# A change to a kernel

A Trainium2 kernel in raw Bass. Each change is traced through the code before it is run; then its result is given, and at the end why.

## The inputs

From the reference program:

~~~python
kernel_name = 'mk_metaformer_d1_conv_nchw512_r2_cfd832'
~~~

The reference program's inputs, by name, type and shape:

~~~text
x: float32 [128, 256, 9, 9]
L0_conv_alpha: float32 [1]
L0_conv_sa_key_w: float32 [256, 1, 3, 3]
L0_conv_sa_key_bn: float32 [4, 256]
L0_conv_sa_att_w1: float32 [256, 16, 1, 1]
L0_conv_sa_att_bn: float32 [4, 256]
L0_conv_sa_att_w2: float32 [32, 8, 1, 1]
L0_conv_sa_att_b2: float32 [32]
L0_conv_se_key_w: float32 [81, 1, 9]
L0_conv_se_key_b: float32 [81]
L0_conv_se_att_w1: float32 [81, 162]
L0_conv_se_att_bn: float32 [4, 81]
L0_conv_se_att_w2: float32 [9, 81]
L0_conv_se_att_b2: float32 [9]
L0_conv_se_val_w: float32 [256, 1, 3, 3]
L0_conv_se_val_b: float32 [256]
L0_ffn_Wr: float32 [8, 256]
L0_ffn_br: float32 [8]
L0_ffn_W1: float32 [8, 256, 512]
L0_ffn_b1: float32 [8, 512]
L0_ffn_W2: float32 [8, 512, 256]
L0_ffn_b2: float32 [8, 256]
~~~

## The kernel

This version passes the check below. Parts that the changes do not touch are left out, as marked.

~~~python
import concourse.bass as bass
from concourse import mybir
from contextlib import ExitStack
BS, C, H, W = 128, 256, 9, 9
HW = H * W
HALVES = C // 128
PIX = 3
PIX_TURNS = HW // PIX
D = 9
EXPERTS, HID = 8, 512
BN_EPS, LN_C_EPS, LN_T_EPS = 1e-5, 1e-6, 1e-5
G = 4
GROUPS = BS // G
PAIRS = GROUPS // 2
TOK = G * HW
SUBS = 3
ROWS = SUBS * 128
TURNS = BS * HW // ROWS
KB = HID // 128
QUAD = 4
QUADS = C // QUAD
DEPTH = 4
CHUNK = 32
AUX = 4624
TAP_ROWS = 64 + 11
PIECE = 512
PIECES = EXPERTS * 4
WSCALE = 64.0
SLOTS = 256
REGION = BS * HW + SLOTS
MOST = (2 * BS * HW + EXPERTS * (SLOTS - 1)) // SLOTS
TILES = MOST + MOST % 2
BAND0, BAND1 = 132, 160
ZLEN = 264
BAND1_START = 96
CREDIT = 2
CREDITED = """k1_c k1_ev tr_c xt_c xb_c v_c ks_c pt_c e_c x1_c fin_c gel_c cv_p mb_p tq_p st_v0 st_v1
              st_v2 st_v3 lg_p raw_p msk_c t_c band_p w2_p xft_c lgr_c rl_p sent0 sent1 sent2 yst0 yst1 yo_c
              back_p""".split()
def metaformer_kernel(nc, x, taps, tap_bn, tap_rows, toeplitz_mask, ident, band_masks, rot_masks, zstrings,
                      key_bias, se_w1, se_bn, se_w2, sa_w1, sa_bn, sa_w2, sa_b2, alpha, router, router_bias,
                      lower, before, region_start, turn, ffn_w, ffn_b1, ffn_b2, out):
    fp32, fp16, bf16 = mybir.dt.float32, mybir.dt.float16, mybir.dt.bfloat16
    ALU, ACT, AX = mybir.AluOpType, mybir.ActivationFunctionType, mybir.AxisListType
    ctx = ExitStack()
    with ctx:
        def sb(name, shape, dt=fp32):
            return ctx.enter_context(nc.sbuf_tensor(name, shape, dt))
        def sem(name):
            return ctx.enter_context(nc.semaphore(name))
        def dram(name, shape):
            return nc.dram_tensor(name, shape, fp32, kind="Internal").ap()
# ... lines 53 to 56 left out
        ident_s = sb("ident_s", [128, 128])
# ... lines 58 to 80 left out
        def take(parts, *dims):
            n = 1
            for d in dims:
                n *= d
            a = pool_[0:parts, cursor[0]:cursor[0] + n]
            cursor[0] += n
            assert cursor[0] <= C * HW
            names = "abcde"[:len(dims)]
            if len(dims) > 1:
                a = a.rearrange(f"p ({' '.join(names)}) -> p {' '.join(names)}",
                                **{m: d for m, d in zip(names, dims)})
            return a
        aux = sb("aux", [128, AUX])
        aux_at = [0]
        def take_aux(parts, *dims, dt=fp32):
            n = 1
            for d in dims:
                n *= d
            words = n if dt != fp16 else n // 2
            a = aux[0:parts, aux_at[0]:aux_at[0] + words]
            aux_at[0] += words
            assert aux_at[0] <= AUX
            a = a if dt == fp32 else a.bitcast(dt)
            names = "abcde"[:len(dims)]
            if len(dims) > 1:
                a = a.rearrange(f"p ({' '.join(names)}) -> p {' '.join(names)}",
                                **{m: d for m, d in zip(names, dims)})
            return a
# ... lines 109 to 113 left out
        ps = ctx.enter_context(nc.psum_tensor("ps", [128, 8, 512], fp32))
# ... lines 115 to 147 left out
        cursor[0] = 0
        w_s = take(128, PIECES * PIECE).bitcast(fp16).rearrange("p (s n) -> p s n", s=2)
        b2_s = take(128, EXPERTS * C)
        stage_at = cursor[0]
        rin_s = take(128, 2, 2, C)
        yo_s = take(128, 2, 2, C)
        stage_s = pool_[:, stage_at:stage_at + 3 * PIECE].rearrange("p (a n) -> p a n", a=3)
        i32, u32 = mybir.dt.int32, mybir.dt.uint32
        pos_s = sb("pos_s", [128, TURNS * 6])
        wt_s = sb("wt_s", [128, TURNS * 6])
        idx_s = sb("idx_s", [128, SUBS, 6], u32)
        base_s = sb("base_s", [128, EXPERTS])
        til_s = sb("til_s", [128, 4, EXPERTS])
        tili_s = sb("tili_s", [128, 2, EXPERTS], i32)
        tabi_s = sb("tabi_s", [1, 2, TILES], i32)
        aux_at[0] = 0
        xf_s = take_aux(128, 3, SUBS, C)
        xs_s = [take_aux(128, HALVES, ROWS) for _ in range(2)]
        xs_at = stage_at + 3 * PIECE
        xs_s.append(pool_[:, xs_at:xs_at + HALVES * ROWS].rearrange("p (h t) -> p h t", h=HALVES))
        bs_s = take_aux(128, 3, SUBS, 10)
        pr_s = take_aux(128, SUBS, 4, EXPERTS)
        cmp_s = take_aux(128, SUBS, EXPERTS, 2, EXPERTS)
        hot_s = take_aux(128, SUBS, 3, EXPERTS)
        tot_s = take_aux(128, EXPERTS)
        at_s = take_aux(128, SUBS, EXPERTS)
        pick_s = take_aux(128, 4, 3, EXPERTS)
        aux_at[0] = 3 * SUBS * C
        tab_s = take_aux(1, 4, TILES)
        tcmp_s = take_aux(1, 2, TILES, EXPERTS)
        zero_s = take_aux(128, 2, C)
        aux_at[0] = 0
        xh_s = take_aux(128, 2, 2, HALVES * SLOTS, dt=fp16)
        hf_s = take_aux(128, KB * SLOTS)
        hh_s = take_aux(128, 2, 2, KB, SLOTS, dt=fp16)
        step_s = take_aux(128, 2, TURNS * 6)
        aux_at[0] = 0
        got_s = take_aux(128, 2, 6, C)
        mix_s = take_aux(128, SUBS, C)
        names = """tapc_c settle_g settle_v settle_p var_c root_c win_out w_in x_in0 x_in1 bn_c norm xn_out
                   k1_out0 k1_outm k1_out1 u_in0 u_in1 xp_c xb_c tr_c xt_c k1_c k1_ev tab_in mask_in tab_c xq_c rk_in0
                   rk_in1 mb_p mb_e0 mb_e1 tq_p pt_c cv_p v_c ks_c r1_c st_v0 st_v1 st_v2 st_v3 ch_d ch_g kq_in0
                   kq_in1 c_in0 c_in1 v_in0 v_in1 t_c se1_p a_c lg_p lgs_c ex_c ar_c arx_c raw_p msk_c sa1_p a2_c
                   l2_p l2m_c e_c band_p x1_c phase_a wst_in0 wst_in1 wst_in2 whi_c wlo_c b2_in rm_p rw_c xs_c
                   t1_p rl_p lgr_c var2_c ln_c rstd_c nmr_c probs_c ex2_c tot_c tri_p xft_c idx_c sent0 sent1
                   sent2 scat0 scat1 scat2 ends_c base_c pad_out tab_r rin0 rin1 tt_p xhi_c xlo_c h_p gel_c hhi_c
                   hlo_c w2_p yo_c yst0 yst1 idx2_c gat0 gat1 mx0_c mix_c back_p fin_c out_s""".split()
        S = {n: sem(n) for n in names}
        def by_pixel(buf):
            return buf[:, :].rearrange("b (c p) -> b p c", p=HW)
        x1_s = big[:, :].rearrange("p (h t) -> p h t", h=HALVES)
        W_IN = 16 * 19
        block = ctx.enter_context(nc.Block())
        @block.sync
        def _(sp):
            half = C * HW // 2
            for h in range(HALVES):
                sp.dma_start(big[:, h * half:(h + 1) * half], x[:, h * half:(h + 1) * half]).then_inc(S[f"x_in{h}"], 16)
            n = 0
            for dst, src in ((ident_s[:, :], ident), (band_s[:, :], band_masks), (rot_s[:, :], rot_masks),
                             (alpha_s[:, 0:1], alpha), (se_w1_s[:, :, :], se_w1), (se_w2_s[:, :], se_w2),
                             (se_bn_s[:, :], se_bn), (sa_w1_s[:, :, :, :], sa_w1), (sa_w2_s[:, :, :], sa_w2),
# ... lines 210 to 219 left out
            def load_bands(i, par):
                sp.wait_ge(S["k1_c"], i - 1 + CREDIT)
                src = u_d[bass.ds(i * PIX, PIX), :, :].rearrange("t c j -> c t j")
                sp.dma_start(u_s[:, par], src).then_inc(S[f"u_in{par}"], 16)
# ... lines 224 to 250 left out
            sp.wait_ge(S["k1_out1"], 16 * (QUADS // DEPTH))
            def load_pair(i, first=False):
                for par in range(2):
                    g = i * 2 + par
# ... lines 255 to 262 left out
                    for dst, src, come in ((kc_s, ks_d, "c_in"), (xc_s, xn_d, "c_in"), (kr_s, k1_d, "rk_in"),
                                           (xr_s, x, "rk_in")):
                        for h in range(HALVES):
                            sp.dma_start(dst[:, par, h],
                                         src[rows, h * 128 * HW:(h + 1) * 128 * HW]
                                         .rearrange("b (c p) -> c b p", p=HW)).then_inc(S[f"{come}{par}"], 16)
            load_pair(0, first=True)
            with sp.Fori(1, PAIRS) as i:
                load_pair(i)
            sp.wait_ge(S["x1_c"], GROUPS + CREDIT)
            sp.dma_start(b2_s, bass.AP(ffn_b2.tensor, 0, [[0, 128], [1, EXPERTS * C]])).then_inc(S["b2_in"], 16)
            def load_piece(n, slot):
                if not isinstance(n, int) or n >= 3:
                    sp.wait_ge(S["wlo_c"], n - 2)
                sp.dma_start(stage_s[:, slot:slot + 1, :],
                             ffn_w[bass.ds(n, 1), :, :].rearrange("n p c -> p n c")).then_inc(S[f"wst_in{slot}"], 16)
# ... lines 279 to 283 left out
            for n in range(TURNS, PIECES):
                load_piece(n, n % 3)
            sp.wait_ge(S["ends_c"], 1)
            for e in range(EXPERTS):
                first_free = sp.value_load(tili_s[0:1, 1, e:e + 1], min_val=e * REGION,
                                           max_val=(e + 1) * REGION - SLOTS)
                sp.dma_start(rows_d[bass.ds(first_free, SLOTS), :].rearrange("(s q) c -> q s c", q=128),
                             zero_s[:, :, :]).then_inc(S["pad_out"], 16)
            sp.dma_start(rows_d[EXPERTS * REGION:, :].rearrange("(s q) c -> q s c", q=128),
                         zero_s[:, :, :]).then_inc(S["pad_out"], 16)
            sp.wait_ge(S["pad_out"], 16 * (EXPERTS + 1))
            for k in range(3):
                sp.wait_ge(S[f"scat{k}"], 96 * (TURNS // 3))
            sp.wait_ge(S["base_c"], 1)
            sp.wait_ge(S["wlo_c"], PIECES)
            def load_rows(t, par):
                row = sp.value_load(tabi_s[0:1, 0, bass.ds(t, 1)], min_val=0, max_val=EXPERTS * REGION)
                sp.dma_start(rin_s[:, par], rows_d[bass.ds(row, SLOTS), :]
                             .rearrange("(s q) c -> q s c", q=128)).then_inc(S[f"rin{par}"], 16)
            def store_rows(t, par):
                sp.dma_start(y_d[bass.ds(t * SLOTS, SLOTS), :].rearrange("(s q) c -> q s c", q=128),
                             yo_s[:, par]).then_inc(S[f"yst{par}"], 16)
            load_rows(0, 0)
            load_rows(1, 1)
            for t in range(2):
                sp.wait_ge(S["tt_p"], t + 1)
                load_rows(t + 2, t)
            with sp.Fori(1, TILES // 2 - 1) as i:
                for par in range(2):
                    t = i * 2 + par
                    sp.wait_ge(S["tt_p"], t + 1)
                    load_rows(t + 2, par)
                    sp.wait_ge(S["yo_c"], t - 1 + CREDIT)
                    store_rows(t - 2, par)
            for t in range(TILES - 4, TILES):
                sp.wait_ge(S["yo_c"], t + 1 + CREDIT)
                store_rows(t, t % 2)
            for g in range(GROUPS):
                turns = -(-(g + 1) * TOK // ROWS)
                sp.wait_ge(S["fin_c"], turns + CREDIT)
                for h in range(HALVES):
                    sp.dma_start(out[g * G:(g + 1) * G, h * 128 * HW:(h + 1) * 128 * HW]
                                 .rearrange("b (c p) -> c b p", p=HW),
                                 x1_s[:, h, g * TOK:(g + 1) * TOK]
                                 .rearrange("c (b p) -> c b p", p=HW)).then_inc(S["out_s"], 16)
            sp.wait_ge(S["out_s"], 16 * HALVES * GROUPS)
        @block.tensor
        def _(pe):
            pe.wait_ge(S["w_in"], W_IN)
            def turn_pixels(i, par):
                pe.wait_ge(S["xp_c"], i + 1)
                pe.wait_ge(S["xt_c"], i - 1 + CREDIT)
                for k in range(PIX):
                    for h in range(HALVES):
                        at = (k % 2) * C + h * 128
                        last = nc.tensor.matmul(ps[:, 2 * par + k // 2, at:at + 128], xp_s[:, par, k, h * 128:(h + 1) * 128],
                                                ident_s[:, :], start=True, stop=True)
                last.then_inc(S["tr_c"], 1)
            def convolve_pixels(i, par, come):
                pe.wait_ge(S[f"u_in{par}"], 16 * come)
                pe.wait_ge(S["xt_c"], i + 1 + CREDIT)
                pe.wait_ge(S["k1_ev"], i - 1 + CREDIT)
                for k in range(PIX):
                    b, at = 4 + 2 * par + k // 2, (k % 2) * C
                    nc.tensor.matmul(ps[:, b, at:at + 132], xt_s[:, par, k, 0:128], u_s[:, par, k, 4:136],
                                     start=True, stop=False, skip_group_check=True)
                    last = nc.tensor.matmul(ps[:, b, at + 124:at + 256], xt_s[:, par, k, 128:256],
                                            u_s[:, par, k, 0:132], start=False, stop=True, skip_group_check=True)
                last.then_inc(S["k1_c"], 1)
# ... lines 353 to 360 left out
            def turn_quad(q, par):
                pe.wait_ge(S["xq_c"], q + 1)
                pe.wait_ge(S["pt_c"], q - 1 + CREDIT)
                for c in range(QUAD):
                    last = nc.tensor.matmul(ps[0:HW, 4 + par, c * BS:(c + 1) * BS], xq_s[:, par, c, :],
                                            ident_s[:, :], start=True, stop=True)
                last.then_inc(S["tq_p"], 1)
# ... lines 368 to 403 left out
            last.then_inc(S["rm_p"], 1)
            def keys(g, par, i, first=False):
                pe.wait_ge(S[f"kq_in{par}"], 32 * (i + 1))
                if not first:
                    pe.wait_ge(S["a_c"], 2 * g)
                for n in range(2):
                    for k in range(2):
                        last = nc.tensor.matmul(ps[0:HW, n, :], se_w1_s[:, k, :],
                                                kq_s[:, par, k, 2 * n:2 * n + 2, :].rearrange("p b j -> p (b j)"),
                                                start=k == 0, stop=k == 1)
                    last.then_inc(S["se1_p"], 1)
            def spatial_1(g, par, i):
                pe.wait_ge(S[f"c_in{par}"], 64 * (i + 1))
                pe.wait_ge(S["e_c"], g + CREDIT)
                for h in range(HALVES):
                    nc.tensor.matmul(ps[:, 2 + h, 0:TOK], sa_w1_s[:, h, 0, :],
                                     kc_s[:, par, h, :, :].rearrange("p b n -> p (b n)"), start=True, stop=False)
                    nc.tensor.matmul(ps[:, 2 + h, 0:TOK], sa_w1_s[:, h, 1, :],
                                     xc_s[:, par, h, :, :].rearrange("p b n -> p (b n)"),
                                     start=False, stop=True).then_inc(S["sa1_p"], 1)
            def spatial_2(g):
                for h in range(HALVES):
                    pe.wait_ge(S["a2_c"], g * 2 + h + 1)
                    nc.tensor.matmul(ps[:, 2 + h, 0:TOK], sa_w2_s[:, h, :], a2_s[:, h, :],
                                     start=True, stop=True).then_inc(S["l2_p"], 1)
            def tap_logits(g, par):
                pe.wait_ge(S["a_c"], 2 * g + 2)
                pe.wait_ge(S["a2_c"], 2 * g + 1)
                for j in range(G * 2):
                    last = nc.tensor.matmul(ps[:, 2, TOK + j * D:TOK + (j + 1) * D],
                                            a_s[:, par, j // 2, (j % 2) * 128:(j % 2 + 1) * 128],
                                            se_w2_s[:, :], start=True, stop=True)
                last.then_inc(S["lg_p"], 1)
            def unmasked(g, par, i):
                pe.wait_ge(S["arx_c"], i)
                for n in range(2):
                    pe.wait_ge(S["msk_c"], 2 * g - 1 + n + CREDIT)
                    for b in range(2):
                        for h in range(HALVES):
                            last = nc.tensor.transpose(ps[:, 5 - n, b * C + h * 128:b * C + (h + 1) * 128],
                                                       arx_s[:, par * 8 + (2 * n + b) * 2 + h, :], ident_s[:, :])
                    last.then_inc(S["raw_p"], 1)
            def band(g, par, i):
# ... lines 447 to 460 left out
                last.then_inc(S["band_p"], 1)
            def pe_turn(i, first=False, front=True, back=True, late=True):
                if front:
                    keys(2 * i, 0, i, first)
# ... lines 465 to 489 left out
            def token_rows(r, slot):
                pe.wait_ge(S["xs_c"], r + 1)
                if not isinstance(r, int) or r > 2:
                    pe.wait_ge(S["xft_c"], r - 2 + CREDIT)
                for s in range(SUBS):
                    for h in range(HALVES):
                        last = nc.tensor.transpose(
                            ps[:, 2 * slot + s // 2, (s % 2) * C + h * 128:(s % 2) * C + (h + 1) * 128],
                            xs_s[slot][:, h, s * 128:(s + 1) * 128], ident_s[:, :])
                last.then_inc(S["t1_p"], 1)
            def token_logits(r, slot):
                pe.wait_ge(S["lgr_c"], r + CREDIT)
                for s in range(SUBS):
                    for h in range(HALVES):
                        last = nc.tensor.matmul(ps[:, 6, s * EXPERTS:(s + 1) * EXPERTS],
                                                xs_s[slot][:, h, s * 128:(s + 1) * 128], router_s[:, h, :],
                                                start=h == 0, stop=h == 1)
                last.then_inc(S["rl_p"], 1)
            def places(r):
                pe.wait_ge(S["tot_c"], r + 1)
                nc.tensor.matmul(ps[:, 7, 0:EXPERTS], before_s[:, :], tot_s[:, :], start=True, stop=True)
                nc.tensor.matmul(ps[:, 7, EXPERTS:2 * EXPERTS], ones_s[:, :], tot_s[:, :],
                                 start=True, stop=True).then_inc(S["tri_p"], 1)
            token_rows(0, 0)
            token_rows(1, 1)
            token_logits(0, 0)
            with pe.Fori(0, TURNS // 3 - 1) as i:
                for k in range(3):
                    token_rows(i * 3 + k + 2, (k + 2) % 3)
                    token_logits(i * 3 + k + 1, (k + 1) % 3)
                    places(i * 3 + k)
            for r in range(TURNS - 3, TURNS):
                if r + 2 < TURNS:
                    token_rows(r + 2, (r + 2) % 3)
                if r + 1 < TURNS:
                    token_logits(r + 1, (r + 1) % 3)
                places(r)
            def turn_rows(t, par, come, first=False):
                pe.wait_ge(S[f"rin{par}"], 16 * come)
                if not first:
                    pe.wait_ge(S["xlo_c"], t - 1)
                for h in range(HALVES):
                    for s in range(2):
                        last = nc.tensor.transpose(ps[:, par, h * SLOTS + s * 128:h * SLOTS + (s + 1) * 128],
                                                   rin_s[:, par, s, h * 128:(h + 1) * 128], ident_s[:, :])
                last.then_inc(S["tt_p"], 1)
            def up(t, par, first=False):
                e = pe.value_load(tabi_s[0:1, 1, bass.ds(t, 1)], min_val=0, max_val=EXPERTS - 1)
                pe.wait_ge(S["xlo_c"], t + 1)
                if not first:
                    pe.wait_ge(S["gel_c"], 4 * (t - 1) + CREDIT)
                pe.sem_inc(S["settle_p"], 1)
                for j in range(KB):
                    o = ps[:, 2 + 2 * par + j // 2, (j % 2) * SLOTS:(j % 2 + 1) * SLOTS]
                    n = 0
                    for k in range(HALVES):
                        for a, b in ((0, 0), (0, 1), (1, 0)):
                            last = nc.tensor.matmul(o, w_s[:, a, bass.ds(e * (4 * PIECE) + (k * HID + j * 128), 128)],
                                                    xh_s[:, par, b, k * SLOTS:(k + 1) * SLOTS],
                                                    start=n == 0, stop=n == 5)
                            n += 1
                    last.then_inc(S["h_p"], 1)
            def down(t, par):
                e = pe.value_load(tabi_s[0:1, 1, bass.ds(t, 1)], min_val=0, max_val=EXPERTS - 1)
                pe.wait_ge(S["hlo_c"], t + 1)
                pe.wait_ge(S["yo_c"], t - 1 + CREDIT)
                for s in range(2):
                    n = 0
                    for j in range(KB):
                        for a, b in ((0, 0), (0, 1), (1, 0)):
                            last = nc.tensor.matmul(ps[:, 6 + par, s * C:(s + 1) * C],
                                                    hh_s[:, par, a, j, s * 128:(s + 1) * 128],
                                                    w_s[:, b, bass.ds(e * (4 * PIECE) + (2 * PIECE + j * C), C)],
                                                    start=n == 0, stop=n == 11)
                            n += 1
                last.then_inc(S["w2_p"], 1)
            pe.wait_ge(S["tab_r"], 1)
            pe.wait_ge(S["wlo_c"], PIECES)
            turn_rows(0, 0, 1, first=True)
            turn_rows(1, 1, 1, first=True)
            up(0, 0, first=True)
            with pe.Fori(0, TILES // 2 - 1) as i:
                for k in range(2):
                    t = i * 2 + 1 + k
                    turn_rows(t + 1, k, i + 2)
                    up(t, 1 - k)
                    down(t - 1, k)
            up(TILES - 1, 1)
            down(TILES - 2, 0)
            down(TILES - 1, 1)
            with pe.Fori(0, TURNS) as g:
                pe.wait_ge(S["mix_c"], g + 1)
                pe.wait_ge(S["fin_c"], g + CREDIT)
                for h in range(HALVES):
                    for s in range(SUBS):
                        last = nc.tensor.transpose(ps[:, h, s * 128:(s + 1) * 128], mix_s[:, s, h * 128:(h + 1) * 128],
                                                   ident_s[0:128, 0:128])
                last.then_inc(S["back_p"], 1)
        @block.vector
        def _(dve):
            done = {"before": 0, "links": 0, "roots": 0}
            def start(ins):
                done["links"] += 1
                ins.then_inc(S["ch_d"], 1)
            def settled():
                dve.wait_ge(S["ch_d"], done["before"] + done["links"])
            def link(ins):
                start(ins)
                settled()
            def inverse_root(var, eps, scale, dst):
                nc.vector.tensor_scalar(dst, var, scale, eps, ALU.mult, ALU.add).then_inc(S["var_c"], 1)
                done["roots"] += 1
                dve.wait_ge(S["root_c"], done["roots"])
                link(nc.vector.reciprocal(dst, dst))
            early, unroll = 60, 15
            def pixel_statistics(first, pixels, run, chans, part):
                with dve.Fori(0, pixels // run) as i:
                    for k in range(run):
                        at = bass.ds(i * run + (first + k), 1)
                        ins = nc.vector.bn_stats(bn_s[:, at, part:part + 2, :].rearrange("p n e s -> p (n e s)"),
                                                 by_pixel(big)[:, at, chans].rearrange("p n c -> p (n c)"))
                    ins.then_inc(S["bn_c"], 1)
# ... lines 612 to 632 left out
            def xn_back(i, par):
                dve.wait_ge(S["xp_c"], i + 1)
                dve.sem_inc(S["settle_v"], 1)
                nc.vector.tensor_copy(by_pixel(big)[:, bass.ds(i * PIX, PIX), :], xp_s[:, par]).then_inc(S["xb_c"], 1)
            def k1_out(i, par):
                dve.wait_ge(S["k1_c"], i + 1 + CREDIT)
                for k in range(0, PIX, 2):
                    n = min(2, PIX - k)
                    ins = nc.vector.tensor_tensor(by_pixel(pool_)[:, bass.ds(i * PIX + k, n), :],
                                                  ps[:, 4 + 2 * par + k // 2, 0:n * C].rearrange("p (k c) -> p k c", k=n),
                                                  kb_s[:, bass.ds(i * PIX + k, n)].unsqueeze(2).to_broadcast([128, n, C]),
                                                  ALU.add)
                ins.then_inc(S["k1_ev"], 1)
# ... lines 646 to 718 left out
            def mask_bands(g):
                for n in range(2):
                    dve.wait_ge(S["raw_p"], g * 2 + n + 1 + CREDIT)
                    raw = ps[:, 5 - n, :].rearrange("p (b c) -> p b c", b=2)
                    nc.vector.tensor_tensor(a0_s[:, 2 * n:2 * n + 2, :], raw[:, :, 0:BAND0],
                                            band_s[:, 0:BAND0].unsqueeze(1).to_broadcast([128, 2, BAND0]), ALU.mult)
                    nc.vector.tensor_tensor(a1_s[:, 2 * n:2 * n + 2, :], raw[:, :, BAND1_START:C],
                                            band_s[:, BAND0:].unsqueeze(1).to_broadcast([128, 2, BAND1]),
                                            ALU.mult).then_inc(S["msk_c"], 1)
            def x1_rows(g):
                return x1_s[:, :, bass.ds(g * TOK, TOK)]
            def without_band(g, par):
                dve.wait_ge(S["e_c"], g + 1 + CREDIT)
                sm, e3 = sm_s[:, par], e_s[:, par].rearrange("p h b n -> p (h b) n")
                nc.vector.reciprocal(sm[:, 0, :], sm[:, 3, :])
                link(nc.vector.tensor_tensor(e3, e3, xc_s[:, par].rearrange("p h b n -> p (h b) n"), ALU.mult))
                link(nc.vector.tensor_tensor(e3, e3, sm[:, 0, :].unsqueeze(2).to_broadcast([128, HALVES * G, HW]),
                                             ALU.mult))
                link(nc.vector.tensor_tensor(e3, e3, kc_s[:, par].rearrange("p h b n -> p (h b) n"), ALU.add))
                dve.wait_ge(S["r1_c"], g + 1)
                nc.vector.scalar_tensor_tensor(x1_rows(g), e_s[:, par].rearrange("p h b n -> p h (b n)"),
                                               alpha_s[:, 1:2], kr_s[:, par].rearrange("p h b n -> p h (b n)"),
                                               ALU.mult, ALU.add).then_inc(S["t_c"], 1)
            def add_band(g):
                dve.wait_ge(S["band_p"], g + 1 + CREDIT)
                dve.wait_ge(S["t_c"], g + 1 + CREDIT)
                rows = x1_rows(g)
                nc.vector.tensor_tensor(rows, rows, ps[:, 6:8, 0:TOK], ALU.add).then_inc(S["x1_c"], 1)
            wide = [128, G * 4, D]
            def tap_maximum(i):
                link(nc.vector.reduce_max(st_s[:, 0, :], lg_s, axis=AX.X))
                nc.vector.tensor_tensor(lg_s, lg_s, st_s[:, 0, :].unsqueeze(2).to_broadcast(wide),
                                        ALU.subtract).then_inc(S["lgs_c"], 1)
# ... lines 752 to 804 left out
            def low_piece(n, slot):
                dve.wait_ge(S["whi_c"], n + 1)
                cols = bass.ds(n * PIECE, PIECE)
                nc.vector.scalar_tensor_tensor(w_s[:, 1, cols], stage_s[:, slot], WSCALE, w_s[:, 0, cols],
                                               ALU.mult, ALU.subtract).then_inc(S["wlo_c"], 1)
            def row_part(slot, s):
                return nc.vector.bn_stats(bs_s[:, slot, s, 0:6],
                                          ps[:, 2 * slot + s // 2, (s % 2) * C:(s % 2 + 1) * C])
            def row_total(slot):
                bs = bs_s[:, slot]
                dve.sem_inc(S["settle_v"], 1)
                for s in range(SUBS):
                    ins = nc.vector.bn_aggr(bs[:, s, 6:8], bs[:, s, 0:6])
                link(ins)
                nc.vector.tensor_scalar(bs[:, :, 8:9], bs[:, :, 7:8], LN_T_EPS, None, ALU.add).then_inc(S["var2_c"], 1)
            def row_offset(r, slot):
                bs = bs_s[:, slot]
                dve.wait_ge(S["rstd_c"], r + 1)
                nc.vector.scalar_tensor_tensor(bs[:, :, 9:10], bs[:, :, 6:7], -1.0, bs[:, :, 8:9],
                                               ALU.mult, ALU.mult).then_inc(S["nmr_c"], 1)
# ... lines 825 to 909 left out
            nc.vector.memset(zero_s[:, :, :], 0.0)
            nc.vector.tensor_copy(tili_s[:, 1, :], base_s[:, :]).then_inc(S["ends_c"], 1)
            for n in range(TURNS, PIECES):
                low_piece(n, n % 3)
# ... lines 914 to 931 left out
            link(nc.vector.reduce_sum(tab_s[:, 1, :], tcmp_s[:, 1], axis=AX.X))
            nc.vector.tensor_scalar(tab_s[:, 2, :], tab_s[:, 0, :], float(EXPERTS), float(SLOTS), ALU.is_lt, ALU.mult)
            link(nc.vector.tensor_tensor(tab_s[:, 1, :], turn_s[:, :], tab_s[:, 1, :], ALU.subtract))
            link(nc.vector.tensor_tensor(tab_s[:, 1, :], tab_s[:, 1, :], tab_s[:, 2, :], ALU.mult))
            link(nc.vector.scalar_tensor_tensor(tab_s[:, 2, :], tab_s[:, 0, :], float(REGION), tab_s[:, 1, :],
                                                ALU.mult, ALU.add))
            link(nc.vector.tensor_scalar(tab_s[:, 3, :], tab_s[:, 0, :], float(EXPERTS - 1), None, ALU.min))
            link(nc.vector.tensor_copy(tabi_s[:, 0, :], tab_s[:, 2, :]))
            nc.vector.tensor_copy(tabi_s[:, 1, :], tab_s[:, 3, :]).then_inc(S["base_c"], 1)
            for k in range(3):
                dve.wait_ge(S[f"scat{k}"], 96 * (TURNS // 3))
            dve.wait_ge(S["pad_out"], 16 * (EXPERTS + 1))
            dve.wait_ge(S["b2_in"], 16)
            dve.sem_inc(S["tab_r"], 1)
            def split_rows(t, par):
                dve.wait_ge(S["xhi_c"], t + 1)
                nc.vector.tensor_tensor(xh_s[:, par, 1, :], ps[:, par, :], xh_s[:, par, 0, :],
                                        ALU.subtract).then_inc(S["xlo_c"], 1)
            def split_hidden(t, par):
                dve.wait_ge(S["gel_c"], 4 * (t + 1) + CREDIT)
                hi, lo = (hh_s[:, par, k].rearrange("p j n -> p (j n)") for k in range(2))
                nc.vector.tensor_copy(hi, hf_s).then_inc(S["hhi_c"], 1)
                dve.wait_ge(S["hhi_c"], t + 1)
                nc.vector.tensor_tensor(lo, hf_s, hi, ALU.subtract).then_inc(S["hlo_c"], 1)
            def scaled_rows(t, par, k):
                e = dve.value_load(tabi_s[0:1, 1, bass.ds(t, 1)], min_val=0, max_val=EXPERTS - 1)
                dve.wait_ge(S["w2_p"], t + 1 + CREDIT)
                dve.wait_ge(S[f"yst{par}"], 16 * k + CREDIT)
                nc.vector.scalar_tensor_tensor(yo_s[:, par], ps[:, 6 + par, :].rearrange("p (s c) -> p s c", s=2),
                                               1.0 / WSCALE, b2_s[:, bass.ds(e * C, C)].unsqueeze(1)
                                               .to_broadcast([128, 2, C]), ALU.mult, ALU.add).then_inc(S["yo_c"], 1)
            split_rows(0, 0)
            split_rows(1, 1)
            pos, new, other = pos_s[:, :], step_s[:, 0, :], step_s[:, 1, :]
            link(nc.vector.tensor_scalar(new, pos, delta[:, 0:1], None, ALU.add))
            for e in range(1, EXPERTS):
                link(nc.vector.tensor_scalar(other, pos, float(e * REGION), cnt[:, e:e + 1], ALU.is_ge, ALU.mult))
                link(nc.vector.tensor_tensor(new, new, other, ALU.add))
            link(nc.vector.tensor_copy(pos, new))
            with dve.Fori(0, TILES // 2 - 1) as i:
                for k in range(2):
                    t = i * 2 + 1 + k
                    split_hidden(t - 1, k)
                    dve.wait_ge(S["h_p"], 4 * t)
                    split_rows(t + 1, k)
                    scaled_rows(t - 1, k, i)
            for t in range(TILES - 2, TILES):
                split_hidden(t, t % 2)
                scaled_rows(t, t % 2, t // 2)
            def ask(g, par):
                dve.sem_inc(S["settle_v"], 1)
                nc.vector.tensor_copy(idx_s[:, par, :], pos_s[:, bass.ds(g * 6, 6)]).then_inc(S["idx2_c"], 1)
            def combine(g, par, come):
                dve.wait_ge(S[f"gat{par}"], 96 * come)
                dve.wait_ge(S["back_p"], g + CREDIT)
                dve.sem_inc(S["settle_v"], 1)
                w0, w1 = (wt_s[:, bass.ds(g * 6 + 3 * k, 3)].unsqueeze(2).to_broadcast([128, SUBS, C]) for k in range(2))
                nc.vector.tensor_tensor(mix_s[:, :, :], got_s[:, par, 0:3, :], w0, ALU.mult).then_inc(S["mx0_c"], 1)
                nc.vector.tensor_tensor(got_s[:, par, 3:6, :], got_s[:, par, 3:6, :], w1, ALU.mult).then_inc(S["mx0_c"], 1)
                dve.wait_ge(S["mx0_c"], 2 * g + 2)
                nc.vector.tensor_tensor(mix_s[:, :, :], mix_s[:, :, :], got_s[:, par, 3:6, :],
                                        ALU.add).then_inc(S["mix_c"], 1)
                dve.wait_ge(S["mix_c"], g + 1)
            def finish(g):
                x1 = x1_s[:, :, bass.ds(g * ROWS, ROWS)]
                dve.wait_ge(S["back_p"], g + 1 + CREDIT)
                nc.vector.tensor_tensor(x1, x1, ps[:, 0:2, 0:ROWS], ALU.add).then_inc(S["fin_c"], 1)
# ... lines 999 to 1011 left out
        def _(act):
            act.wait_ge(S["var_c"], 1)
            nc.scalar.activation(stats[:, 1, :], stats[:, 1, :], ACT.Sqrt).then_inc(S["root_c"], 1)
            def normalise(i, par):
                act.wait_ge(S["tr_c"], i - 1 + CREDIT)
                act.wait_ge(S["xb_c"], i - 1 + CREDIT)
                for k in range(PIX):
                    at = bass.ds(i * PIX + k, 1)
                    ins = nc.scalar.activation(xp_s[:, par, k:k + 1, :], by_pixel(big)[:, at, :], ACT.Identity,
                                               bias=stats[:, 2, at], scale=stats[:, 1, at])
                ins.then_inc(S["xp_c"], 1)
            def transposed(i, par):
                act.wait_ge(S["tr_c"], i + 1 + CREDIT)
                act.wait_ge(S["k1_c"], i - 1 + CREDIT)
                nc.scalar.activation(xt_s[:, par].rearrange("p k c -> p (k c)"),
                                     ps[:, 2 * par:2 * par + 2, :].rearrange("p b n -> p (b n)")[:, 0:PIX * C],
                                     ACT.Copy).then_inc(S["xt_c"], 1)
            act.wait_ge(S["norm"], 1)
            normalise(0, 0)
# ... lines 1031 to 1045 left out
            with act.Fori(0, C // CHUNK) as i:
                for n in range(0, 9, 2):
# ... lines 1048 to 1051 left out
                    nc.scalar.activation(m_s[:, :, :, n * 9:(n + 1) * 9].rearrange("p c v m -> p m v c"),
                                         flat.rearrange("p (m v c) -> p m v c", m=9, v=2), ACT.Copy).then_inc(S["mb_e0"], 1)
                for k in range(CHUNK // QUAD):
                    q, par = i * (CHUNK // QUAD) + k, k % DEPTH
# ... lines 1056 to 1059 left out
                    nc.scalar.activation(v_s[:, par].rearrange("p (k c) n -> p k c n", k=2), cv[:, :, :, 0, :],
                                         ACT.Copy).then_inc(S["v_c"], 1)
                    nc.scalar.activation(ks_s[:, par].rearrange("p (k c) n -> p k c n", k=2), cv[:, :, :, 1, :],
                                         ACT.Relu).then_inc(S["ks_c"], 1)
            act.wait_ge(S["phase_a"], 1)
            def residues(i):
                act.wait_ge(S["ar_c"], i + 1)
                act.wait_ge(S["raw_p"], 4 * i + CREDIT)
                nc.scalar.activation(arx_s.rearrange("p j (t n) -> p j t n", n=16),
                                     ar_s.unsqueeze(2).to_broadcast([128, G * 4, 8, 16]),
                                     ACT.Copy).then_inc(S["arx_c"], 1)
            def attentions(i, first=False):
                for par in range(2):
                    g = i * 2 + par
# ... lines 1074 to 1101 left out
            def tokens(r, slot):
                if not isinstance(r, int) or r > 2:
                    act.wait_ge(S["rl_p"], r - 2 + CREDIT)
                nc.scalar.activation(xs_s[slot], x1_s[:, :, bass.ds(r * ROWS, ROWS)], ACT.Copy).then_inc(S["xs_c"], 1)
            def deviations(r, slot):
                v = bs_s[:, slot, :, 8:9]
                act.wait_ge(S["var2_c"], r + 1)
                nc.scalar.activation(v, v, ACT.Ln).then_inc(S["ln_c"], 1)
                act.wait_ge(S["ln_c"], r + 1)
                nc.scalar.activation(v, v, ACT.Exp, scale=-0.5).then_inc(S["rstd_c"], 1)
            def rows(r, i, slot):
                act.wait_ge(S["nmr_c"], r + 1)
                act.wait_ge(S[f"sent{slot}"], i + CREDIT)
                for s in range(SUBS):
                    ins = nc.scalar.activation(xf_s[:, slot, s, :], ps[:, 2 * slot + s // 2, (s % 2) * C:(s % 2 + 1) * C],
                                               ACT.Identity, bias=bs_s[:, slot, s, 9:10], scale=bs_s[:, slot, s, 8:9])
                ins.then_inc(S["xft_c"], 1)
            def high_piece(n, slot, come):
                act.wait_ge(S[f"wst_in{slot}"], 16 * come)
                nc.scalar.activation(w_s[:, 0, bass.ds(n * PIECE, PIECE)], stage_s[:, slot], ACT.Copy,
                                     scale=WSCALE).then_inc(S["whi_c"], 1)
            def act_turn(r, i, slot, ahead=2):
                if ahead > 1:
                    tokens(r + 2, (slot + 2) % 3)
                high_piece(r, slot, i + 1)
                act.wait_ge(S["probs_c"], r + 1)
                nc.scalar.activation(pr_s[:, :, 2, :], pr_s[:, :, 1, :], ACT.Exp).then_inc(S["ex2_c"], 1)
                if ahead:
                    deviations(r + 1, (slot + 1) % 3)
                    rows(r + 1, i + (slot + 1) // 3, (slot + 1) % 3)
            tokens(0, 0)
            tokens(1, 1)
            deviations(0, 0)
            rows(0, 0, 0)
            with act.Fori(0, TURNS // 3 - 1) as i:
                for k in range(3):
                    act_turn(i * 3 + k, i, k)
            for r in range(TURNS - 3, TURNS):
                act_turn(r, r // 3, r % 3, ahead=TURNS - 1 - r)
            for n in range(TURNS, PIECES):
                high_piece(n, n % 3, n // 3 + 1)
            act.wait_ge(S["tab_r"], 1)
            def high_rows(t, par, first=False):
                act.wait_ge(S["tt_p"], t + 1)
                if not first:
                    act.wait_ge(S["h_p"], 4 * (t - 1))
                nc.scalar.activation(xh_s[:, par, 0, :], ps[:, par, :], ACT.Copy).then_inc(S["xhi_c"], 1)
            def gelu(t, par, first=False):
                e = act.value_load(tabi_s[0:1, 1, bass.ds(t, 1)], min_val=0, max_val=EXPERTS - 1)
                if not first:
                    act.wait_ge(S["hlo_c"], t)
                for j in range(KB):
                    act.wait_ge(S["h_p"], 4 * t + j // 2 * 2 + 2)
                    nc.scalar.activation(hf_s[:, j * SLOTS:(j + 1) * SLOTS],
                                         ps[:, 2 + 2 * par + j // 2, (j % 2) * SLOTS:(j % 2 + 1) * SLOTS], ACT.Gelu,
                                         bias=b1_s[:, bass.ds(e * KB + j, 1)], scale=1.0 / WSCALE).then_inc(S["gel_c"], 1)
            high_rows(0, 0, first=True)
            high_rows(1, 1, first=True)
            gelu(0, 0, first=True)
            with act.Fori(0, TILES // 2 - 1) as i:
                for k in range(2):
                    t = i * 2 + 1 + k
                    high_rows(t + 1, k)
                    gelu(t, 1 - k)
            gelu(TILES - 1, 1)
        @block.gpsimd
        def _(pool):
            for n in CREDITED:
                pool.sem_inc(S[n], CREDIT)
            pool.wait_ge(S["w_in"], W_IN)
            def settle():
                pool.sem_inc(S["settle_g"], 1)
            pool.wait_ge(S["tab_c"], 1)
            with pool.Fori(0, QUADS // 2) as i:
                for par in range(2):
                    q = i * 2 + par
# ... lines 1178 to 1181 left out
            pool.wait_ge(S["phase_a"], 1)
            with pool.Fori(0, PAIRS) as i:
                for par in range(2):
                    g = i * 2 + par
# ... lines 1186 to 1196 left out
            def scatter(r, i, slot, relay=True):
                pool.wait_ge(S["xft_c"], r + 1 + CREDIT)
                pool.wait_ge(S["idx_c"], r + 1)
                settle()
                for k in range(6):
                    nc.gpsimd.indirect_dma_start(
                        out=rows_d[:, :], out_offset=bass.IndirectOffsetOnAxis(ap=idx_s[:, slot, k:k + 1], axis=0),
                        in_=xf_s[:, slot, k % 3, :], in_offset=None).then_inc(S[f"scat{slot}"], 16)
                if relay:
                    before, come = (slot + 2) % 3, (i + 1 if slot else i)
                    pool.wait_ge(S[f"scat{before}"], 96 * come)
                    pool.sem_inc(S[f"sent{before}"], 1)
            for r in range(3):
# ... lines 1210 to 1213 left out
            for par in range(2):
                pool.wait_ge(S[f"yst{par}"], 16 * (TILES // 2) + CREDIT)
            pool.wait_ge(S["w2_p"], TILES + CREDIT)
            def gather(r, par):
                pool.wait_ge(S["idx2_c"], r + 1)
                settle()
                for k in range(6):
                    nc.gpsimd.indirect_dma_start(
                        out=got_s[:, par, k, :], out_offset=None, in_=y_d[:, :],
                        in_offset=bass.IndirectOffsetOnAxis(ap=idx_s[:, par, k:k + 1], axis=0))\
                      .then_inc(S[f"gat{par}"], 16)
# ... lines 1225 to 1228 left out
def _shape_constants(np):
# ... lines 1230 to 1251 left out
    before = (r[:, None] < r[None]).astype(np.float32)
    region = np.tile(np.arange(EXPERTS, dtype=np.float32) * REGION, (128, 1))
    tiles = np.arange(TILES, dtype=np.float32)[None]
    lower = np.tile(np.tril(np.ones((EXPERTS, EXPERTS)), -1).reshape(1, -1), (128, 1))
    f = np.float32
    return toep, np.concatenate([band0, band1], 1).astype(f), rot.astype(f), rows, lower.astype(f), before, region, tiles
def kernel(**inputs):
# ... lines 1259 to 1263 left out
    toep, bands, rot, rows, lower, before, region, tiles = _shape_constants(np)
# ... lines 1265 to 1284 left out
    def halves(a):
        return np.ascontiguousarray(a.reshape(HALVES, 128, -1).transpose(1, 0, 2))
# ... lines 1287 to 1305 left out
    for name, a in arrays.items():
        a = np.ascontiguousarray(a)
        feeds[f"in_{name}"] = a
        args.append(nc.dram_tensor(f"in_{name}", a.shape, mb.dt.from_np(a.dtype), kind="ExternalInput").ap())
    args.append(nc.dram_tensor("out_0", (BS, C * HW), mb.dt.float32, kind="ExternalOutput").ap())
# ... lines 1311 to 1314 left out
~~~

## The check

Each version is built for the chip and then run in the instruction-level simulator with its race detector on. The run must end, and the outputs must be finite and agree with the reference within bounds. A version can fail by a data race, a semaphore race, a deadlock, NaN or inf, wrong values, a read of memory that it has not written, or a refusal by the build. The simulator fills memory that was never written with NaN and refuses most reads of bytes that still belong to an earlier tile.

## Change 1, to the kernel above

~~~diff
--- before.py
+++ after.py
@@ -160,6 +160,7 @@
         til_s = sb("til_s", [128, 4, EXPERTS])
         tili_s = sb("tili_s", [128, 2, EXPERTS], i32)
         tabi_s = sb("tabi_s", [1, 2, TILES], i32)
+        xr_pair = sb("xr_pair", [128, 2, 2, 2 * C], fp16)
         aux_at[0] = 0
         xf_s = take_aux(128, 3, SUBS, C)
         xs_s = [take_aux(128, HALVES, ROWS) for _ in range(2)]
@@ -190,7 +191,7 @@
                    kq_in1 c_in0 c_in1 v_in0 v_in1 t_c se1_p a_c lg_p lgs_c ex_c ar_c arx_c raw_p msk_c sa1_p a2_c
                    l2_p l2m_c e_c band_p x1_c phase_a wst_in0 wst_in1 wst_in2 whi_c wlo_c b2_in rm_p rw_c xs_c
                    t1_p rl_p lgr_c var2_c ln_c rstd_c nmr_c probs_c ex2_c tot_c tri_p xft_c idx_c sent0 sent1
-                   sent2 scat0 scat1 scat2 ends_c base_c pad_out tab_r rin0 rin1 tt_p xhi_c xlo_c h_p gel_c hhi_c
+                   sent2 scat0 scat1 scat2 ends_c base_c pad_out tab_r rin0 rin1 xb_in0 xb_in1 settle_s xhi_c xlo_c h_p gel_c hhi_c
                    hlo_c w2_p yo_c yst0 yst1 idx2_c gat0 gat1 mx0_c mix_c back_p fin_c out_s""".split()
         S = {n: sem(n) for n in names}
         def by_pixel(buf):
@@ -303,19 +304,38 @@
             def store_rows(t, par):
                 sp.dma_start(y_d[bass.ds(t * SLOTS, SLOTS), :].rearrange("(s q) c -> q s c", q=128),
                              yo_s[:, par]).then_inc(S[f"yst{par}"], 16)
-            load_rows(0, 0)
-            load_rows(1, 1)
+            def turn_rows(t, par):
+                sp.wait_ge(S["xlo_c"], t + 1)
+                if not isinstance(t, int) or t >= 2:
+                    sp.wait_ge(S["h_p"], 4 * (t - 1))
+                sp.sem_inc(S["settle_s"], 1)
+                for s in range(2):
+                    sp.dma_start_transpose(
+                        xh_s[:, par].rearrange("p a (h t) -> p (a h) t", h=HALVES)[:, :, s * 128:(s + 1) * 128],
+                        xr_pair[:, par, s, :]).then_inc(S[f"xb_in{par}"], 16)
             for t in range(2):
-                sp.wait_ge(S["tt_p"], t + 1)
+                load_rows(t, t)
+            for t in range(2):
+                turn_rows(t, t)
                 load_rows(t + 2, t)
-            with sp.Fori(1, TILES // 2 - 1) as i:
+            for t in range(2, 4):
+                turn_rows(t, t % 2)
+                load_rows(t + 2, t % 2)
+                if t == 3:
+                    sp.wait_ge(S["yo_c"], 1 + CREDIT)
+                    store_rows(0, 0)
+            with sp.Fori(2, TILES // 2 - 1) as i:
                 for par in range(2):
                     t = i * 2 + par
-                    sp.wait_ge(S["tt_p"], t + 1)
+                    turn_rows(t, par)
                     load_rows(t + 2, par)
-                    sp.wait_ge(S["yo_c"], t - 1 + CREDIT)
-                    store_rows(t - 2, par)
-            for t in range(TILES - 4, TILES):
+                    sp.wait_ge(S["yo_c"], t - 2 + CREDIT)
+                    store_rows(t - 3, 1 - par)
+            for t in range(TILES - 2, TILES):
+                turn_rows(t, t % 2)
+                sp.wait_ge(S["yo_c"], t - 2 + CREDIT)
+                store_rows(t - 3, 1 - t % 2)
+            for t in range(TILES - 3, TILES):
                 sp.wait_ge(S["yo_c"], t + 1 + CREDIT)
                 store_rows(t, t % 2)
             for g in range(GROUPS):
@@ -524,18 +544,9 @@
                 if r + 1 < TURNS:
                     token_logits(r + 1, (r + 1) % 3)
                 places(r)
-            def turn_rows(t, par, come, first=False):
-                pe.wait_ge(S[f"rin{par}"], 16 * come)
-                if not first:
-                    pe.wait_ge(S["xlo_c"], t - 1)
-                for h in range(HALVES):
-                    for s in range(2):
-                        last = nc.tensor.transpose(ps[:, par, h * SLOTS + s * 128:h * SLOTS + (s + 1) * 128],
-                                                   rin_s[:, par, s, h * 128:(h + 1) * 128], ident_s[:, :])
-                last.then_inc(S["tt_p"], 1)
-            def up(t, par, first=False):
+            def up(t, par, come, first=False):
                 e = pe.value_load(tabi_s[0:1, 1, bass.ds(t, 1)], min_val=0, max_val=EXPERTS - 1)
-                pe.wait_ge(S["xlo_c"], t + 1)
+                pe.wait_ge(S[f"xb_in{par}"], 32 * come)
                 if not first:
                     pe.wait_ge(S["gel_c"], 4 * (t - 1) + CREDIT)
                 pe.sem_inc(S["settle_p"], 1)
@@ -565,16 +576,13 @@
                 last.then_inc(S["w2_p"], 1)
             pe.wait_ge(S["tab_r"], 1)
             pe.wait_ge(S["wlo_c"], PIECES)
-            turn_rows(0, 0, 1, first=True)
-            turn_rows(1, 1, 1, first=True)
-            up(0, 0, first=True)
+            up(0, 0, 1, first=True)
             with pe.Fori(0, TILES // 2 - 1) as i:
                 for k in range(2):
                     t = i * 2 + 1 + k
-                    turn_rows(t + 1, k, i + 2)
-                    up(t, 1 - k)
+                    up(t, 1 - k, i + 1 + k)
                     down(t - 1, k)
-            up(TILES - 1, 1)
+            up(TILES - 1, 1, TILES // 2)
             down(TILES - 2, 0)
             down(TILES - 1, 1)
             with pe.Fori(0, TURNS) as g:
@@ -945,7 +953,7 @@
             dve.sem_inc(S["tab_r"], 1)
             def split_rows(t, par):
                 dve.wait_ge(S["xhi_c"], t + 1)
-                nc.vector.tensor_tensor(xh_s[:, par, 1, :], ps[:, par, :], xh_s[:, par, 0, :],
+                nc.vector.tensor_tensor(xr_pair[:, par, :, C:2 * C], rin_s[:, par], xr_pair[:, par, :, 0:C],
                                         ALU.subtract).then_inc(S["xlo_c"], 1)
             def split_hidden(t, par):
                 dve.wait_ge(S["gel_c"], 4 * (t + 1) + CREDIT)
@@ -971,9 +979,8 @@
             with dve.Fori(0, TILES // 2 - 1) as i:
                 for k in range(2):
                     t = i * 2 + 1 + k
+                    split_rows(t + 1, k)
                     split_hidden(t - 1, k)
-                    dve.wait_ge(S["h_p"], 4 * t)
-                    split_rows(t + 1, k)
                     scaled_rows(t - 1, k, i)
             for t in range(TILES - 2, TILES):
                 split_hidden(t, t % 2)
@@ -1141,11 +1148,11 @@
             for n in range(TURNS, PIECES):
                 high_piece(n, n % 3, n // 3 + 1)
             act.wait_ge(S["tab_r"], 1)
-            def high_rows(t, par, first=False):
-                act.wait_ge(S["tt_p"], t + 1)
-                if not first:
-                    act.wait_ge(S["h_p"], 4 * (t - 1))
-                nc.scalar.activation(xh_s[:, par, 0, :], ps[:, par, :], ACT.Copy).then_inc(S["xhi_c"], 1)
+            def high_rows(t, par, come):
+                act.wait_ge(S[f"rin{par}"], 16 * come)
+                if not isinstance(come, int) or come > 1:
+                    act.wait_ge(S[f"xb_in{par}"], 32 * (come - 1))
+                nc.scalar.activation(xr_pair[:, par, :, 0:C], rin_s[:, par], ACT.Copy).then_inc(S["xhi_c"], 1)
             def gelu(t, par, first=False):
                 e = act.value_load(tabi_s[0:1, 1, bass.ds(t, 1)], min_val=0, max_val=EXPERTS - 1)
                 if not first:
@@ -1155,13 +1162,13 @@
                     nc.scalar.activation(hf_s[:, j * SLOTS:(j + 1) * SLOTS],
                                          ps[:, 2 + 2 * par + j // 2, (j % 2) * SLOTS:(j % 2 + 1) * SLOTS], ACT.Gelu,
                                          bias=b1_s[:, bass.ds(e * KB + j, 1)], scale=1.0 / WSCALE).then_inc(S["gel_c"], 1)
-            high_rows(0, 0, first=True)
-            high_rows(1, 1, first=True)
+            high_rows(0, 0, 1)
+            high_rows(1, 1, 1)
             gelu(0, 0, first=True)
             with act.Fori(0, TILES // 2 - 1) as i:
                 for k in range(2):
                     t = i * 2 + 1 + k
-                    high_rows(t + 1, k)
+                    high_rows(t + 1, k, i + 2)
                     gelu(t, 1 - k)
             gelu(TILES - 1, 1)
         @block.gpsimd
~~~

### Trace

1. Hunks in order.
 - New SBUF tensor `xr_pair` [128, 2, 2, 512] fp16, 4096 bytes per partition.
 - Semaphore names: `tt_p` leaves; `xb_in0`, `xb_in1`, `settle_s` come.
 - SP: `turn_rows` issues two `dma_start_transpose` from `xr_pair` into `xh_s`; the load/store loop is re-cut, stores moving to row t-3.
 - PE: `turn_rows` and its use of banks 0 and 1 are deleted; `up` takes `come` and waits on `xb_in`; the loop calls change.
 - DVE: `split_rows` reads `rin_s` and the high half of `xr_pair`; the loop puts it first and drops the `h_p` wait.
 - ACT: `high_rows` reads `rin_s`, writes `xr_pair`, and waits on `rin` and `xb_in`.

2. Names and space. Does anything printed still use `tt_p`? The printed uses (SP, PE, ACT) are all replaced, and `CREDITED` does not list it. Semaphores grow by two, and the printed name list is below the 256 on the core, of which some are reserved. `big` and `pool_` take about 82,944 bytes each and `aux` 18,496. The remaining declarations are partly left out, so the total cannot be formed; growth is 4096 bytes.

3. Shapes of the transpose. `xh_s[:, par]` is [128, 2, 512]; split with h=2 and merged it is [128, 4, 256], since the step of a (512) is twice the step of h (256). The slice at s gives [128, 4, 128]. The source `xr_pair[:, par, s, :]` is [128, 512]: columns 0:256 high, 256:512 low. Its 128-column blocks are (a=0,h=0), (0,1), (1,0), (1,1), which is the merged (a h) order. Element counts agree: 65,536 on both sides. `up` reads `xh_s[:, par, b, k * SLOTS:(k + 1) * SLOTS]`, with token s*128+q at offset s*128+q, and `rin_s` holds row s*128+q at [q, s]. The layout matches the old PSUM one.

4. Is the transpose legal? The Trainium skill's DMA page asks for HWDGE, a 2-byte dtype, an SBUF destination, a partition count that is a multiple of 16, and 32-byte alignment. SP, fp16, 128 partitions and offsets of 256 bytes meet these as far as printed; tensor bases are not printed. The same page warns that two transposing streams corrupt each other. All these transposes come from SP, and the printed GpSimd DMAs are plain indirect copies, so there is one stream.

5. Producers before first read. ACT `high_rows(0,0,1)` waits `rin0 >= 16`, writes the high half and increments `xhi_c`. DVE waits `xhi_c >= 1`, writes the low half and increments `xlo_c`. SP waits `xlo_c >= 1` and then issues both DMAs, so all 512 columns are written. DVE reads `rin_s` with no `rin` wait of its own; ACT's wait plus `xhi_c` carries that order. The operands are [128, 2, 256] in each position, both inputs start at partition 0, and the fp16 output is in SBUF.

6. Reuse of `xr_pair`. Can ACT overwrite slot 0 at turn 2 while turn 0's DMA reads it? `high_rows(2,0,2)` waits `xb_in0 >= 32`, both DMAs in full. A middle turn, t=40: i=19, k=0, come=21, wait 640 = 20 prior turns × 32 (0 to 38). Last, t=87: i=42, k=1, come=44, wait 32*43, turns 1 to 85 odd. DVE's low write follows through `xhi_c`.

7. Reuse of `xh_s`. The removed waits were PE's `xlo_c`, ACT's `h_p` and DVE's `h_p`. SP now has `sp.wait_ge(S["h_p"], 4 * (t - 1))`: t=2 waits 4, the four increments of `up(0)`; t=87 waits 344, all of `up(85)`. Matmuls complete in program order per the TensorE page, so counting is sound.
 The first writes of the two slots cover aux words 0 to 1023, formerly `xf_s`. SP waited all `scat` counts before loading rows, so the scatter's reads have finished.

8. Do the waits in `up` name the right turn? `up(0,0,1)` waits 32. In the loop, i=0 gives `up(1,1,1)` and `up(2,0,2)`; i=20 gives `up(41,1,21)` and `up(42,0,22)`; `up(87,1,44)` is the last, and turn 87 is the 44th odd turn. Could increments of turn t+2 help meet turn t's wait? Turn t+2 on SP needs `xlo_c >= t+3`, hence ACT's pass of the full `xb_in` count for turn t. No mixture is possible between turns, and each threshold needs both DMAs of its turn.

9. `rin_s` reuse: `load_rows(t + 2, par)` follows SP's `xlo_c >= t+1`, which implies both ACT's and DVE's reads of turn t are finished. Two loads on one `rin` semaphore never overlap for the same reason.

10. Stores. TILES: MOST = 22776 // 256 = 88, even, so 88. SP stores 0 at t=3; `Fori(2, 43)` runs t=4 to 85, storing 1 to 82; t=86 and 87 store 83 and 84; the final loop stores 85, 86, 87. Parity `1 - par` matches odd row 1 at t=4. `yo_c >= t-2+CREDIT` equals row t-3 plus one. Loads reach t+2 = 87 at t=85. Every row occurs once.

11. Deadlock. DVE at i=0: `split_rows(2)` needs `xhi_c` 3; ACT gets there after `gelu(0)`, needing `up(0)`, needing turn 0, already issued, and `load_rows(2)`, also issued. Then `split_hidden(0)`, `down(0)` after `up(1)`, and `scaled_rows(0)`. Then `split_rows(3)` needs `high_rows(3)` after `gelu(1)`, which needs `hlo_c >= 1`, already given.
 In general SP's `turn_rows(t)` needs `split_rows(t)`, which on DVE follows `scaled_rows(t-3)`, which needs the store of t-5, and SP issued that during turn t-2. For t=7: row 4 needs store 2, issued at t=5. ACT `high_rows(t)` follows `gelu(t-2)`, which needs `up(t-2)` and turn t-2, earlier on SP; its `hlo_c >= t-2` needs `split_hidden(t-3)`, which DVE does before `split_rows(t)`.
 Tail: `scaled_rows(86)` needs 43 stores on `yst0`, rows 0 to 84; store 84 is issued at t=87, after turn 87, whose `split_rows(87)` came in DVE's last loop trip. `scaled_rows(87)` needs store 85, reached after `yo_c` counts row 85. No cycle.

12. PSUM. Banks 0 and 1 are now idle in this phase; later `back` transposes wait on `mix_c`, far downstream. `up(0)` writes banks 2 and 3, last read by ACT `rows` and DVE in routing; `xb_in0` carries SP, then `xlo_c`, then `xhi_c`, so both readers precede it.
 Gather into `got_s` waits for `w2_p` of all tiles, after PE consumed every `xh_s` DMA.

13. Weighing. Arithmetic is unchanged: the same high/low fp16 split, now before rather than after transposing. No fault is found. The riskiest new access is the transposing DMA's write of `xh_s`, closed by `sp.wait_ge(S["h_p"], 4 * (t - 1))` on one side and `pe.wait_ge(S[f"xb_in{par}"], 32 * come)` on the other. What remains is the builder's view of the 3-D destination and the unprinted part of the SBUF sum. The forecast is a pass.

Verdict before the run: it passes the check (chance of passing: 80 in 100).

### Result

The version failed with a data race.

~~~text
RaceCondition: Single-core race (core 0)
READ(tabi_s) without proper synchronization with prior op WRITE(tabi_s) which is DVE instruction #2234, but this READ is only synchronized with DVE instructions through #2233.
Prior Instruction I-4442 : DVE TensorCopy wait:S[ch_d]>=915 out=[dt.int32@tabi_s_set+88:[[176, 1], [1, 88]]] in=[dt.float32@aux_set+2568:[[4624, 1], [1, 88]]]  update:S[base_c]++1
Current Instruction I-1592 :  PE TensorLoad wait:S[wlo_c]>=32 out=[R[PE_tmp_load_tabi_s_1591]] in=[dt.int32@tabi_s_set+88:[[176, 1], [1, 1]]] 
~~~

## Trying a fix

PE instruction I-1592, the `value_load` of `tabi_s[0:1, 1, ...]` in `up(0, 0, 1, first=True)`, races with DVE #2234, the last table copy, which raises `base_c`. PE has passed `tab_r` and `wlo_c` >= 32. DVE raises `tab_r` with a bare `sem_inc` and never waits for that copy; the `link` before it covers only #2233. Formerly PE's `turn_rows` waited on `rin0` first, and SP loads rows only after `base_c`; deleting `turn_rows` removed that order, and the `xb_in` wait stands below the read. DVE must wait for `base_c` before it raises `tab_r`. Mending it there makes the table signal true for PE and ACT alike, rather than only moving one read. The printed `gelu` and `scaled_rows` reads already follow `rin` through ACT.

~~~diff
--- before.py
+++ after.py
@@ -951,4 +951,5 @@
             dve.wait_ge(S["pad_out"], 16 * (EXPERTS + 1))
             dve.wait_ge(S["b2_in"], 16)
+            dve.wait_ge(S["base_c"], 1)
             dve.sem_inc(S["tab_r"], 1)
             def split_rows(t, par):
~~~

The final copy completes before `base_c` reaches 1, and `tab_r` now follows that wait, so PE's first table read follows #2234. The copy is already issued and depends on nothing later, so no cycle arises; no space or semaphore is added. What remains is a fault that the early stop hid, chiefly in the transposing DMA's layout or its race tracking. The counts for `xb_in`, `h_p` and the stores recount correctly, so a pass is likely. Chance of passing: 82 in 100.

The patched version passed the check.

The run confirms that PE's first read of `tabi_s` is now ordered after the copy, and no second fault showed; the patched version was not run on a chip. The patch cures the fault at its source. It gives up little: the new wait stands after DVE's `scat`, `pad_out` and `b2_in` waits, so DVE can still enter those while the copy is in flight, and only `tab_r` and what follows it are held. A `pe.wait_ge(S["base_c"], 1)` before `up(0, 0, 1, first=True)` is another place.

## Why change 1 failed

The deciding rule is the Trainium skill's PSUM page: an increment made by a sequencer instruction can fire while an earlier engine instruction is still in flight, whereas one attached to the producing instruction fires when that instruction completes. `dve.sem_inc(S["tab_r"], 1)` is of the first kind and `.then_inc(S["base_c"], 1)` of the second. Before the change, PE's wait on `rin0` protected the read. A chip is therefore exposed too: PE could load an unwritten expert number. Not run there.

The trace in hindsight. No step visited the `value_load` in `up`. Step 7 listed "The removed waits were PE's `xlo_c`, ACT's `h_p` and DVE's `h_p`" and omitted `pe.wait_ge(S[f"rin{par}"], 16 * come)`, as well as ACT's and SP's waits on `tt_p`. Step 8 examined `xb_in` only for the matmul operand, and step 12's use of `xb_in0` holds for the PSUM writes of `up(0)`, which follow that wait, but does not cover the register load, which precedes it in program order.

Step 5 checked the producers of `xr_pair` and `rin_s`, but not of `tabi_s`. Step 13's finding that nothing was wrong therefore rested on an incomplete list.

The printed code showed it: `up` opens with the load, and among the printed lines of the failing version only SP waits on `base_c`. The trace's counts, such as TILES = 88 and the store and `come` sequences, recount correctly, and the patched version passed with them unchanged.

To carry over. When a wait is deleted from an engine's queue, on a DMA or on anything else, list every later access on that queue, register loads included, that relied on it, directly or through another engine. A bare `sem_inc` after a compute write does not replace that order unless the engine has first waited for an increment that covers the write, as the patch makes DVE do, or has executed an explicit drain.
